# A change to a kernel

A Trainium2 kernel in raw Bass. Each change is traced through the code before it is run; then its result is given, and at the end why.

## The inputs

From the reference program:

~~~python
kernel_name = 'mk_decoder_preln_d1_seqx_r8_7953c6'
~~~

The reference program's inputs, by name, type and shape:

~~~text
x: float32 [32, 64, 512]
ctx_4096: float32 [32, 64, 512]
pos_BxS2: int32 [32, 64]
mask_BxSxS2_ik0: int32 [32, 64, 64]
L0_attn_w_qkv: float32 [768, 512]
L0_attn_b_qkv: float32 [768]
L0_attn_w_dense: float32 [512, 512]
L0_attn_b_dense: float32 [512]
L0_xattn_Wq: float32 [512, 4096]
L0_xattn_Wk: float32 [512, 1024]
L0_xattn_Wv: float32 [512, 1024]
L0_xattn_Wo: float32 [4096, 512]
L0_ffn_gate_q: int32 [1792, 512]
L0_ffn_gate_s: float32 [1792, 4]
L0_ffn_up_q: int32 [1792, 512]
L0_ffn_up_s: float32 [1792, 4]
L0_ffn_down_q: int32 [512, 1792]
L0_ffn_down_s: float32 [512, 14]
~~~

## The kernel

This version passes the check below. Parts that the changes do not touch are left out, as marked.

~~~python
from contextlib import ExitStack
import numpy as np
import concourse.bass as bass
from concourse import mybir
F32 = mybir.dt.float32
F32R = mybir.dt.float32r
F16 = mybir.dt.float16
I32 = mybir.dt.int32
U8 = mybir.dt.uint8
ALU = mybir.AluOpType
ACT = mybir.ActivationFunctionType
AX_X = mybir.AxisListType.X
P = 128
B, S, D = 32, 64, 512
T = B * S
TILES = T // P
GROUP = 4
GROUPS = TILES // GROUP
GT = GROUP * P
KT = D // P
G = 8
HPG = 4
HD_SELF, HD_X = 16, 128
SCALE_SELF = 1.0 / HD_SELF
SCALE_X = float(np.float32(1.0) / np.sqrt(np.float32(HD_X)))
FILL_SELF = float(np.finfo(np.float32).min)
FILL_X = -1.0e9 / SCALE_X
MAX_POS = 512
FF = 1792
FCH = FF // 256
EPS = 1e-5
class Signal:
    def __init__(self, nc, ctx, name, per=0, step=1, base=0):
        self.sem = ctx.enter_context(nc.semaphore(name))
        self.per, self.step, self.base = per, step, base
    def at(self, turn, n):
        value = (turn * self.per + n + 1 + self.base) * self.step
# ... lines 38 to 47 stand in the diff
    def __getitem__(self, use):
        return self.banks[self.order.index(use) % len(self.banks)]
    def last_reads(self, turn, use):
        n = self.order.index(use) - len(self.banks)
        if n >= 0:
            return [(signal.sem, signal.at(turn, event)) for signal, event in self.readers(self.order[n])]
        return [(signal.sem, signal.at(turn, -1)) for old in self.order[-len(self.banks):] for signal, _ in self.readers(old)]
CONSTS = 7
def settle(eng, m):
    eng.sem_inc(m["settled"][eng.engine].sem, 1)
def split3(nc, out, wh, wl, xh, xl, first, last):
    nc.tensor.matmul(out, wh, xh, start=first, stop=False)
    nc.tensor.matmul(out, wh, xl, start=False, stop=False)
    return nc.tensor.matmul(out, wl, xh, start=False, stop=last)
def build(nc, io, out):
    KB = 1024
    BASE = 2 * KB
    outer = ExitStack()
    with outer:
        names = {}
        def at(name, kb, shape, dt):
            n = 1
            for s in shape:
                n *= s
            assert BASE + kb * KB + n * mybir.dt.size(dt) <= 229368, name
            names[name] = (kb, n)
            return nc.alloc_sbuf_tensor_at(name, [P, n], dt, offset=int(BASE + kb * KB))
        XR, XT, WR, ER, FR = 0, 32, 96, 128, 160
        x_res = at("x_res", XR, [TILES * D], F32)
        ident = at("ident", FR, [P], F32)
        small = at("small", FR + 0.5, [128], F32)
        mask8 = at("mask8", FR + 1, [B * S], U8)
        cosx = at("cosx", FR + 3, [T], F32)
        sinx = at("sinx", FR + 11, [T], F32)
        F0 = FR + 19
# ... lines 83 to 106 left out
        consts_in = Signal(nc, outer, "consts_in", step=16)
        settled = {e.engine: Signal(nc, outer, n) for e, n in ((nc.gpsimd, "settled_pool"), (nc.vector, "settled_dve"))}
        with ExitStack() as ctx:
# ... lines 110 to 120 left out
            loaded = Signal(nc, ctx, "setup_loaded", step=16)
            pos_in = Signal(nc, ctx, "pos_in", step=16)
            mask_in = Signal(nc, ctx, "mask_in", step=16)
            x_in = Signal(nc, ctx, "x_in", step=16)
            w_in = [Signal(nc, ctx, f"w_in{r}", step=16) for r in range(RING)]
            w_hi = Signal(nc, ctx, "w_hi")
            w_lo = Signal(nc, ctx, "w_lo")
            poss = Signal(nc, ctx, "pos_ready")
            oh = Signal(nc, ctx, "onehot_ready")
            tabp = Signal(nc, ctx, "tables_in_psum")
            cosd = Signal(nc, ctx, "cos_ready")
            sind = Signal(nc, ctx, "sin_ready")
            dve = Signal(nc, ctx, "stats_step")
            rt = Signal(nc, ctx, "sqrt_ready")
# ... lines 135 to 137 left out
            for k2 in range(2):
                chunks.append((tabv[:, 2 * k2:2 * k2 + 2, :], (2, 256), tab_h[:, k2 * 512:k2 * 512 + 512],
                               tab_l[:, k2 * 512:k2 * 512 + 512]))
            for k in range(KT):
                for h in range(2):
                    c = k * 1024 + h * 512
                    chunks.append((io["w_qkv"][k * P:(k + 1) * P, h * 512:(h + 1) * 512], None,
                                   wqk_h[:, c:c + 512], wqk_l[:, c:c + 512]))
            chunks.append((io["w_qkv"].rearrange("(k p) n -> p k n", p=P)[:, :, 1024:1152], (KT, P),
                           wv_h[:, :], wv_l[:, :]))
            for k in range(KT):
                chunks.append((io["w_dense"][k * P:(k + 1) * P, :], None,
                               wd_h[:, k * D:(k + 1) * D], wd_l[:, k * D:(k + 1) * D]))
            assert len(chunks) == NCH
# ... lines 152 to 165 left out
            def _(act):
# ... lines 167 to 173 left out
                for b in range(2):
                    act.dma_start(mask_i[b * S:(b + 1) * S, :].rearrange("q (b k) -> q b k", k=S),
                                  io["mask"].rearrange("b q k -> q b k")).then_inc(mask_in.sem, 16)
# ... lines 177 to 235 left out
                                             start=(k == 0), stop=False)
                            last = nc.tensor.matmul(psT[m][:, :], tab_l[:, c:c + P], onehot[:, k * 512:(k + 1) * 512],
                                                    start=False, stop=(k == 3))
                        last.then_inc(tabp.sem, 1)
        self_attention(nc, at, io, locals())
        cross_keys_values(nc, at, io, locals())
        cross_attention(nc, at, io, locals())
        feed_forward(nc, at, io, out, locals())
def self_attention(nc, at, io, m):
    WR, XT, ER, A0 = m["WR"], m["XT"], m["ER"], m["A0"]
    wqk_h, wqk_l, wd_h, wd_l, wv_h, wv_l = (m[n] for n in ("wqk_h", "wqk_l", "wd_h", "wd_l", "wv_h", "wv_l"))
    xr, mv, rstd, stats, ident = m["xr"], m["mv"], m["rstd"], m["stats"], m["ident"]
    xt_h = at("xta_h", XT + 16, [KT * GT], F32R)
    xt_l = at("xta_l", XT + 24, [KT * GT], F32R)
    ct_h = at("cta_h", XT + 32, [2 * KT * P], F32R)
    ct_l = at("cta_l", XT + 36, [2 * KT * P], F32R)
    on = at("ona", XT + 40, [GROUP * D], F32)
    r16 = {n: at(n, A0 + 4 * i, [4 * GT], F16) for i, n in enumerate(("qa_h", "qa_l", "ka_h", "ka_l"))}
    A1 = A0 + 16
    t1 = at("t1a", A1, [2 * GT], F32)
    sw = at("swa", A1 + 4, [2 * GT], F32)
    va_h = at("va_h", A1 + 8, [GT], F16)
    va_l = at("va_l", A1 + 9, [GT], F16)
    v32 = at("v32a", A1 + 10, [GT], F32)
    xn = at("xna", A1 + 12, [2 * D], F32)
    sums = at("sums_a", A1 + 16, [32], F32)
    rinv = at("rinv_a", A1 + 16.25, [32], F32)
    mx = at("mx_a", A1 + 16.5, [4 * 8], F32)
    qm_h = at("qm_h", ER, [2 * 2048], F16)
    qm_l = at("qm_l", ER + 8, [2 * 2048], F16)
    pr = at("pr_a", ER + 16, [4 * 512], F32)
    pt_h = at("pta_h", ER + 24, [4 * 512], F16)
    pt_l = at("pta_l", ER + 28, [4 * 512], F16)
    with ExitStack() as ctx:
# ... lines 270 to 276 stand in the diff
        s_qp = sig("a_proj_psum", 8)
        s_sw, s_t1, s_t2, s_r = sig("a_swapped", 8), sig("a_cos_term", 8), sig("a_sin_term", 8), sig("a_roped", 8)
        s_rh, s_rl = sig("a_roped_hi", 8), sig("a_roped_lo", 8)
        s_qmh, s_qml = sig("a_q_masked_hi", 8), sig("a_q_masked_lo", 8)
        s_S = sig("a_scores_psum", 16)
        s_fill, s_pred, s_mx, s_sub = sig("a_filled", 16), sig("a_causal", 16), sig("a_max", 16), sig("a_less_max", 16)
        s_exp, s_sum, s_T = sig("a_exp", 16), sig("a_sum", 16), sig("a_pT_psum", 16)
        s_ph, s_pl, s_O = sig("a_pT_hi", 16), sig("a_pT_lo", 16), sig("a_o_psum", 16)
        s_ri, s_on = sig("a_inv_sum", 8), sig("a_o_normal", 8)
# ... lines 286 to 331 stand in the diff
            return steps
        def readers(kind, n):
            return {"lnT": (s_xl, n), "v": (s_v32, n), "proj": (s_t1, n), "dense": (s_cl, n), "y": (s_xr, n)}[kind]
        class Products:
            def __init__(self, i):
                self.turn = i
                self.uses = [x for x in turn_steps(i) if x[0] in ("lnT", "v", "proj", "dense", "y")]
            def __getitem__(self, use):
                return psQ[self.uses.index(use) % 2]
            def last_reads(self, use):
                n = self.uses.index(use) - 2
                if n >= 0:
                    kind, event, ahead = self.uses[n]
                    signal, event = readers(kind, event)
                    return [(signal.sem, signal.at(self.turn + ahead, event))]
                return [(s_t1.sem, s_t1.at(self.turn + 1, -1)), (s_cl.sem, s_cl.at(self.turn, -1)),
                        (s_xr.sem, s_xr.at(self.turn, -1))]
        def program(eng, step):
            def turn(i):
                bank = Products(i)
                for kind, n, ahead in turn_steps(i):
                    step(i + ahead, kind, n, bank, (kind, n, ahead))
            turn(-1)
            with eng.Fori(0, GROUPS - 1) as i:
                turn(i)
            turn(GROUPS - 1)
        COL = lambda t, hp, b: ((t * 2 + hp) * 2 + b) * S
        @block.tensor
        def _(pe):
            start(pe, s_xp, s_vp, s_qp, s_S, s_T, s_O, s_cp, s_Y)
            def step(i, kind, n, bank, use):
                if kind in ("lnT", "v", "proj", "dense", "y"):
                    for read, value in bank.last_reads(use):
                        pe.wait_ge(read, value)
                if kind == "lnT":
                    pe.wait_ge(s_xn.sem, s_xn.at(i, n))
                    for k in range(KT):
                        c = (n % 2) * D + k * P
                        last = nc.tensor.transpose(bank[use][:, k * P:(k + 1) * P], xn[:, c:c + P], ident[:, :])
                    last.then_inc(s_xp.sem, 1)
                if kind == "v":
                    pe.wait_ge(s_xl.sem, s_xl.at(i, 3))
                    for t in range(4):
                        for k in range(KT):
                            c = k * GT + t * P
                            last = split3(nc, bank[use][:, t * P:(t + 1) * P], xt_h[:, c:c + P], xt_l[:, c:c + P],
                                          wv_h[:, k * P:(k + 1) * P], wv_l[:, k * P:(k + 1) * P], k == 0, k == KT - 1)
                    last.then_inc(s_vp.sem, 1)
                if kind == "proj":
                    for k in range(KT):
                        c = k * 1024 + (n % 2) * 512 + (n // 2) * P
                        last = split3(nc, bank[use][:, :], wqk_h[:, c:c + P], wqk_l[:, c:c + P],
                                      xt_h[:, k * GT:(k + 1) * GT], xt_l[:, k * GT:(k + 1) * GT], k == 0, k == KT - 1)
                    last.then_inc(s_qp.sem, 1)
                if kind == "score":
                    j, u, g, ring = n // 4, n // 2 % 2, n % 2, n // 2 % 2
                    pe.wait_ge(s_qmh.sem, s_qmh.at(i, n // 2))
# ... lines 389 to 395 stand in the diff
                                q = ring * 2048 + (t * 2 + b) * 512 + (4 * g + 2 * hp) * S
                                kk = j * GT + (2 * u + t) * P + b * S
                                last = split3(nc, psS[n % 2][:, COL(t, hp, b):COL(t, hp, b) + S],
                                              qm_h[:, q:q + P], qm_l[:, q:q + P],
                                              r16["ka_h"][:, kk:kk + S], r16["ka_l"][:, kk:kk + S], True, True)
# ... lines 401 to 407 stand in the diff
                    last.then_inc(s_T.sem, 1)
                if kind == "pv":
                    j, u, g = n // 4, n // 2 % 2, n % 2
                    pe.wait_ge(s_pl.sem, s_pl.at(i, n))
# ... lines 412 to 418 stand in the diff
                                rows = slice(b * S, (b + 1) * S)
                                o = ((t * 2 + g) * 2 + hp) * HD_SELF
                                c = (n % 4) * 512 + (t * 2 + hp) * P
                                vc = (2 * u + t) * P + (2 * j + g) * HD_SELF
                                last = split3(nc, psO[b][:, o:o + HD_SELF], pt_h[rows, c:c + P], pt_l[rows, c:c + P],
                                              va_h[rows, vc:vc + HD_SELF], va_l[rows, vc:vc + HD_SELF], True, True)
                    last.then_inc(s_O.sem, 1)
                if kind == "dense":
                    pe.wait_ge(s_on.sem, s_on.at(i, 6 + n // 2))
                    src = on[:, n * D:(n + 1) * D].rearrange("p (b g c) -> p b g c", b=2, g=2)
                    for gh in range(2):
                        for b in range(2):
                            dst = bank[use][:, gh * 256:(gh + 1) * 256].rearrange("p (h t) -> p h t", h=2)
                            last = nc.tensor.transpose(dst[:, :, b * S:(b + 1) * S], src[:, b, gh, :], ident[:, :])
                    last.then_inc(s_cp.sem, 1)
                if kind == "y":
                    pe.wait_ge(s_cl.sem, s_cl.at(i, n))
                    for k in range(KT):
                        c = (n % 2) * 512 + k * P
                        last = split3(nc, bank[use][:, :], ct_h[:, c:c + P], ct_l[:, c:c + P],
                                      wd_h[:, k * D:(k + 1) * D], wd_l[:, k * D:(k + 1) * D], k == 0, k == KT - 1)
                    last.then_inc(s_Y.sem, 1)
            program(pe, step)
        def mask_heads(engine_op, half, qm, n):
            j, u, ring = n // 2, n % 2, n % 2
            src = r16[half][:, j * GT + u * 256:j * GT + (u + 1) * 256].rearrange("p (c q) -> p c q", q=S)
            dst = qm[:, ring * 2048:(ring + 1) * 2048].rearrange("p (c h q) -> p c h q", h=8, q=S)
            for h in range(8):
                last = engine_op(dst[:, :, h, :], src, m["hmask"][:, h:h + 1])
            return last
        @block.scalar
        def _(act):
            start(act, s_xh, s_vh, s_sw, s_rh, s_exp, s_ph, s_ch, s_qml)
            def step(i, kind, n, bank, use):
                if kind == "lnT":
                    act.wait_ge(s_xp.sem, s_xp.at(i, n))
                    act.wait_ge(s_qp.sem, s_qp.at(i, -1))
                    dst = xt_h[:, :].rearrange("p (k t) -> p k t", k=KT)[:, :, n * P:(n + 1) * P]
                    nc.scalar.activation(dst, bank[use][:, :].rearrange("p (k t) -> p k t", k=KT), ACT.Copy).then_inc(s_xh.sem, 1)
                if kind == "v_split":
                    act.wait_ge(s_v32.sem, s_v32.at(i, 0))
                    act.wait_ge(s_O.sem, s_O.at(i, -1))
# ... lines 461 to 467 stand in the diff
                if kind == "rope":
                    o, j = (n % 2) * GT, n // 2
                    dst = r16["qa_h" if n % 2 == 0 else "ka_h"]
                    act.wait_ge(s_r.sem, s_r.at(i, n))
                    act.wait_ge(s_S.sem, s_S.at(i - 1, 4 * j + 3))
                    act.wait_ge(s_qmh.sem, s_qmh.at(i - 1, 2 * j + 1))
# ... lines 474 to 480 stand in the diff
                    o = (n % 4) * 512
                    act.wait_ge(s_sub.sem, s_sub.at(i, n))
                    nc.scalar.activation(pr[:, o:o + 512], pr[:, o:o + 512], ACT.Exp, scale=SCALE_SELF).then_inc(s_exp.sem, 1)
# ... lines 484 to 494 stand in the diff
        @block.gpsimd
        def _(pool):
            start(pool, s_bd, s_r, s_fill, s_sub)
            def step(i, kind, n, bank, use):
                if kind == "lnT":
                    pool.wait_ge(s_xn.sem, s_xn.at(i, n))
                    settle(pool, m)
                    nc.gpsimd.tensor_tensor(xr(i * 4 + n), xr(i * 4 + n), m["bd_row"][:, :], ALU.add).then_inc(s_bd.sem, 1)
                if kind == "rope":
                    o = (n % 2) * GT
                    pool.wait_ge(s_t1.sem, s_t1.at(i, n))
                    pool.wait_ge(s_t2.sem, s_t2.at(i, n))
# ... lines 507 to 514 stand in the diff
                    o = (n % 4) * 512
                    pool.wait_ge(s_mx.sem, s_mx.at(i, n))
                    v3 = pr[:, o:o + 512].rearrange("p (c k) -> p c k", k=S)
                    mb = mx[:, (n % 4) * 8:(n % 4) * 8 + 8].rearrange("p (c k) -> p c k", k=1).to_broadcast([P, 8, S])
                    nc.gpsimd.tensor_tensor(v3, v3, mb, ALU.subtract).then_inc(s_sub.sem, 1)
            program(pool, step)
        @block.vector
        def _(v):
# ... lines 523 to 529 stand in the diff
                                            ALU.subtract, ALU.mult).then_inc(s_xn.sem, 1)
                if kind == "ln_lo":
                    v.wait_ge(s_xh.sem, s_xh.at(i, n))
                    hi = xt_h[:, :].rearrange("p (k t) -> p k t", k=KT)[:, :, n * P:(n + 1) * P]
                    lo = xt_l[:, :].rearrange("p (k t) -> p k t", k=KT)[:, :, n * P:(n + 1) * P]
                    nc.vector.tensor_tensor(lo, bank["lnT", n, 1][:, :].rearrange("p (k t) -> p k t", k=KT), hi.bitcast(F32),
                                            ALU.subtract).then_inc(s_xl.sem, 1)
                if kind == "v32":
                    v.wait_ge(s_vp.sem, s_vp.at(i, 0))
                    bb = m["bv_row"][:, :].rearrange("p (t c) -> p t c", t=1).to_broadcast([P, 4, P])
                    nc.vector.tensor_tensor(v32[:, :].rearrange("p (t c) -> p t c", t=4),
                                            bank["v", 0, 1][:, :].rearrange("p (t c) -> p t c", t=4), bb,
                                            ALU.add).then_inc(s_v32.sem, 1)
                if kind == "v_split":
                    v.wait_ge(s_vh.sem, s_vh.at(i, 0))
                    nc.vector.tensor_tensor(va_l[:, :], v32[:, :], va_h[:, :], ALU.subtract).then_inc(s_vl.sem, 1)
                if kind == "rope":
                    o = (n % 2) * GT
                    j = n // 2
                    bias = (m["q_b"], m["k_b"])[n % 2][:, j:j + 1]
                    bias_s = (m["q_bs"], m["k_bs"])[n % 2][:, j:j + 1]
# ... lines 551 to 557 stand in the diff
                                                   ALU.add, ALU.mult).then_inc(s_t2.sem, 1)
                if kind == "rope_lo":
                    o, jj = (n % 2) * GT, slice(n // 2 * GT, (n // 2 + 1) * GT)
                    v.wait_ge(s_rh.sem, s_rh.at(i, n))
                    if n % 2 == 0:
                        v.wait_ge(s_qml.sem, s_qml.at(i - 1, n + 1))
                    hi, lo = ("qa_h", "qa_l") if n % 2 == 0 else ("ka_h", "ka_l")
# ... lines 565 to 571 stand in the diff
                    o = (n % 4) * 512
                    v.wait_ge(s_S.sem, s_S.at(i, n))
                    v.wait_ge(s_fill.sem, s_fill.at(i, n))
                    cm = m["causal"][:, :].rearrange("p (c k) -> p c k", c=1).to_broadcast([P, 8, S])
                    v3 = pr[:, o:o + 512].rearrange("p (c k) -> p c k", k=S)
# ... lines 577 to 595 stand in the diff
                if kind == "split_pT":
                    o = (n % 4) * 512
                    v.wait_ge(s_ph.sem, s_ph.at(i, n))
                    nc.vector.tensor_tensor(pt_l[:, o:o + 512], psP[n % 2][:, :], pt_h[:, o:o + 512],
                                            ALU.subtract).then_inc(s_pl.sem, 1)
                if kind == "norm":
                    j, u, ring = n // 2, n % 2, n % 2
                    v.wait_ge(s_O.sem, s_O.at(i, 2 * n + 1))
                    v.wait_ge(s_ri.sem, s_ri.at(i, n))
                    v.wait_ge(s_cp.sem, s_cp.at(i, -1))
                    for b in range(2):
                        rb = rinv[:, ring * 16:(ring + 1) * 16].rearrange("p (t b c x) -> p t b c x", t=2, b=2, x=1)[:, :, b, :, :]
                        dst = on[:, 2 * u * D:(2 * u + 2) * D].rearrange("p (t b j c) -> p t b j c", t=2, b=2, j=4)[:, :, b, j, :]
                        last = nc.vector.tensor_tensor(dst.rearrange("p t (c d) -> p t c d", d=HD_SELF),
                                                       psO[b][:, 0:128].rearrange("p (t c d) -> p t c d", t=2, d=HD_SELF),
                                                       rb.to_broadcast([P, 2, 4, HD_SELF]), ALU.mult)
                    last.then_inc(s_on.sem, 1)
                if kind == "dense":
                    c = (n % 2) * 512
                    v.wait_ge(s_ch.sem, s_ch.at(i, n))
                    nc.vector.tensor_tensor(ct_l[:, c:c + 512], bank[use][:, :], ct_h[:, c:c + 512].bitcast(F32),
                                            ALU.subtract).then_inc(s_cl.sem, 1)
                if kind == "y":
                    v.wait_ge(s_Y.sem, s_Y.at(i, n))
                    v.wait_ge(s_bd.sem, s_bd.at(i, n))
                    nc.vector.tensor_tensor(xr(i * 4 + n), bank[use][:, :], xr(i * 4 + n), ALU.add).then_inc(s_xr.sem, 1)
                    v.wait_ge(s_xr.sem, s_xr.at(i, n))
                    nc.vector.bn_stats(stats[:, bass.ds((i * 4 + n) * 6, 6)], xr(i * 4 + n)).then_inc(s_st.sem, 1)
            program(v, step)
            v.wait_ge(s_st.sem, s_st.at(0, TILES - 1))
def cross_keys_values(nc, at, io, m):
    WR, XT, ER, F0 = m["WR"], m["XT"], m["ER"], m["F0"]
    cosx, sinx, ident, kscr, vscr = m["cosx"], m["sinx"], m["ident"], m["kscr"], m["vscr"]
    wk_h = at("wkx_h", WR, [G * KT * P], F32R)
    wk_l = at("wkx_l", WR + 16, [G * KT * P], F32R)
# ... lines 631 to 641 left out
    with ExitStack() as ctx:
        ps = [ctx.enter_context(nc.psum_tensor(f"psK{n}", [P, 512], F32)) for n in range(4)]
        def sig(name, per, step=1):
            return Signal(nc, ctx, name, per, step, base=1)
# ... lines 646 to 649 left out
        s_kp, s_sw, s_t1, s_t2, s_r = sig("k_psum", 8), sig("k_swapped", 8), sig("k_cos_term", 8), sig("k_sin_term", 8), sig("k_roped", 8)
        s_rh, s_rl = sig("k_hi", 8), sig("k_lo", 8)
# ... lines 652 to 655 left out
        steps = [("ct", t) for t in range(4)]
        for n in range(8):
            steps += [("k", n), ("v", n)]
        order = steps
# ... lines 660 to 664 left out
        for g in range(G):
            src = io["wk"].rearrange("(k p) n -> p k n", p=P)[:, :, g * P:(g + 1) * P]
            chunks.append((src, KT, wk_h[:, g * 512:(g + 1) * 512], wk_l[:, g * 512:(g + 1) * 512]))
        for c in range(2 * KT):
            src = io["wv"][(c // 2) * P:(c // 2 + 1) * P, (c % 2) * 512:(c % 2 + 1) * 512]
            chunks.append((src, 1, wv_h[:, c * 512:(c + 1) * 512], wv_l[:, c * 512:(c + 1) * 512]))
        st = lambda c: stage[:, (c % RING) * 512:(c % RING + 1) * 512]
        @block.sync
        def _(sp):
            start(sp, *c_in, *w_in, *s_ko, *s_vo)
            def load_ctx(tile, t):
                sp.dma_start(cin[:, t * D:(t + 1) * D], io["ctx"][bass.ds(tile * P, P), :]).then_inc(c_in[t].sem, 16)
# ... lines 677 to 682 left out
            def turn(i, more):
                for kind, n in steps:
# ... lines 685 to 687 left out
                    if kind == "k":
                        sp.wait_ge(s_rl.sem, s_rl.at(i, n))
# ... lines 690 to 696 left out
            with sp.Fori(0, GROUPS - 1) as i:
                turn(i, True)
            turn(GROUPS - 1, False)
# ... lines 700 to 703 left out
        def _(pool):
            start(pool, s_t2)
            with pool.Fori(0, GROUPS) as i:
                for kind, n in steps:
# ... lines 708 to 714 left out
        def _(act):
# ... lines 716 to 719 left out
            with act.Fori(0, GROUPS) as i:
                for kind, n in steps:
# ... lines 722 to 727 left out
                    if kind == "k":
                        o = (n % 2) * GT
                        act.wait_ge(s_kp.sem, s_kp.at(i, n))
                        act.wait_ge(s_r.sem, s_r.ring(i, n, 2))
                        nc.scalar.activation(sw[0:64, o:o + GT], bank[kind, n][64:128, :], ACT.Copy)
                        nc.scalar.activation(sw[64:128, o:o + GT], bank[kind, n][0:64, :], ACT.Copy).then_inc(s_sw.sem, 1)
                    if kind == "v":
# ... lines 735 to 738 left out
                        act.wait_ge(s_r.sem, s_r.at(i, n))
# ... lines 740 to 743 left out
        def _(v):
            start(v, w_lo, s_cl, s_t1, s_r, s_rl)
# ... lines 746 to 748 left out
            with v.Fori(0, GROUPS) as i:
                for kind, n in steps:
# ... lines 751 to 756 left out
                    if kind == "k":
                        o = (n % 2) * GT
                        v.wait_ge(s_sw.sem, s_sw.at(i, n))
                        v.wait_ge(s_rl.sem, s_rl.ring(i, n, 2))
                        nc.vector.tensor_tensor(t1[:, o:o + GT], bank[kind, n][:, :], cosx[:, bass.ds(i * GT, GT)],
                                                ALU.mult).then_inc(s_t1.sem, 1)
                    if kind == "v":
# ... lines 764 to 766 left out
                        nc.vector.tensor_tensor(t1[:, o:o + GT], t1[:, o:o + GT], sw[:, o:o + GT], ALU.add).then_inc(s_r.sem, 1)
                        v.wait_ge(s_rh.sem, s_rh.at(i, n))
                        v.wait_ge(s_r.sem, s_r.at(i, n))
                        nc.vector.tensor_tensor(ks[:, 2 * o + GT:2 * o + 2 * GT], t1[:, o:o + GT], ks[:, 2 * o:2 * o + GT],
                                                ALU.subtract).then_inc(s_rl.sem, 1)
        @block.tensor
        def _(pe):
            start(pe, s_cp, s_kp, s_vp)
            with pe.Fori(0, GROUPS) as i:
                for kind, n in steps:
# ... lines 777 to 799 left out
def normalise_and_transpose(nc, ctx, m, xt_h, xt_l, xn, banks, tag):
    mv, rstd, stats, ident, xr = m["mv"], m["rstd"], m["stats"], m["ident"], m["xr"]
    names = ("var", "sqrt", "rstd", "xn", "xnT_psum", "xT_hi", "xT_lo")
    s_var, s_sq, s_rs, s_xn, s_xp, s_xh, s_xl = (Signal(nc, ctx, f"{tag}_{n}", 4) for n in names)
# ... lines 804 to 806 left out
    def vector(v):
# ... lines 808 to 814 left out
        for n in range(TILES + 1):
            if n < TILES:
                if n >= 2:
                    v.wait_ge(s_xp.sem, s_xp.at(0, n - 2))
# ... lines 819 to 824 left out
    def scalar(act):
        act.wait_ge(s_var.sem, TILES + 1)
        nc.scalar.activation(rstd[:, :], rstd[:, :], ACT.Sqrt).then_inc(s_sq.sem, 1)
        for n in range(TILES):
            act.wait_ge(s_xp.sem, s_xp.at(0, n))
            nc.scalar.activation(halves(xt_h, n, 0), banks[n % R][:, :].rearrange("p (k t) -> p k t", k=KT),
                                 ACT.Copy).then_inc(s_xh.sem, 1)
    def tensor(pe):
        for n in range(TILES):
# ... lines 834 to 839 left out
            last.then_inc(s_xp.sem, 1)
        pe.wait_ge(s_xl.sem, s_xl.at(0, TILES - 1))
    return vector, scalar, tensor
def cross_attention(nc, at, io, m):
# ... lines 844 to 861 left out
    with ExitStack() as ctx:
        ps = [ctx.enter_context(nc.psum_tensor(f"psX{n}", [P, 512], F32)) for n in range(8)]
        psQ, psS, psP, psO, psY = ps[0:2], ps[2], ps[3], ps[4:6], ps[6:8]
        def sig(name, per, step=1):
            return Signal(nc, ctx, name, per, step, base=1)
# ... lines 867 to 869 left out
        s_qp, s_sw, s_t1, s_t2, s_r = (sig(f"x_{n}", 16) for n in ("q_psum", "q_swapped", "q_cos_term", "q_sin_term", "q_roped"))
        s_rh, s_rl = sig("x_q_hi", 16), sig("x_q_lo", 16)
        s_S, s_fill, s_pred, s_mx, s_sub, s_exp = (sig(f"x_{n}", 8) for n in ("scores", "filled", "kept", "max", "less_max", "exp"))
        s_sum, s_ri, s_nm, s_T, s_pt, s_O = (sig(f"x_{n}", 8) for n in ("sum", "inv_sum", "normal", "pT_psum", "pT", "oT_psum"))
        s_oh, s_ol = sig("x_oT_hi", 16), sig("x_oT_lo", 8)
        s_Y, s_xr, s_st = sig("x_out_psum", 16), sig("x_residual", 16), sig("x_stats", 16)
        ln_v, ln_a, ln_p = normalise_and_transpose(nc, ctx, m, xt_h, xt_l, xn, psQ + [psS, psP], "x_ln")
        block = ctx.enter_context(nc.Block())
        def section(tg, more):
            nxt = tg + 1
            out = [("w2", tg, 0), ("N", tg, 1), ("q", nxt, 0), ("w2", tg, 1), ("T", tg, 0), ("q", nxt, 1),
                   ("w2", tg, 2), ("rope", nxt, 0), ("PV", tg, 0), ("w2", tg, 3), ("q", nxt, 2), ("T", tg, 1),
                   ("rope", nxt, 1), ("q", nxt, 3), ("rope", nxt, 2), ("PV", tg, 1), ("Y", tg, 0),
                   ("rope", nxt, 3), ("w1", tg, 0), ("Y", tg, 1), ("w1", tg, 1), ("Y", tg, 2), ("w1", tg, 2),
                   ("w1", tg, 3), ("S", nxt, 0), ("Y", tg, 3), ("S", nxt, 1), ("N", nxt, 0)]
            return [s for s in out if (s[1] < GROUPS or more) and (s[0] != "w2" or tg == 0)
                    and (s[0] != "w1" or (tg == GROUPS - 2 and more))]
        def program(eng, step, prologue):
            prologue()
            for h in range(HPG):
                step(-1, "q", GROUPS, h, True)
                step(-1, "rope", GROUPS, h, True)
            for kind, n in (("S", 0), ("S", 1), ("N", 0)):
                step(-1, kind, GROUPS, n, True)
            def turn(i, more):
# ... lines 895 to 897 left out
            with eng.Fori(0, G - 1) as i:
                turn(i, True)
            turn(G - 1, False)
# ... lines 901 to 905 left out
        def _(sp):
# ... lines 907 to 925 left out
            def turn(i, more):
                for tg in range(GROUPS):
# ... lines 928 to 935 left out
                    if tg < GROUPS - 1 or more:
                        sp.wait_ge(s_O.sem, s_O.at(i, 2 * tg - 1))
# ... lines 938 to 941 left out
            with sp.Fori(0, G - 1) as i:
                turn(i, True)
            turn(G - 1, False)
        @block.tensor
        def _(pe):
            start(pe, s_qp, s_S, s_T, s_O, s_Y)
            def step(i, kind, tg, n, more):
# ... lines 949 to 958 left out
                if kind == "S":
                    j, u = s_event(i, tg, n)
                    if n == 0:
                        pe.wait_ge(s_rl.sem, s_rl.at(j, 2 * u + 3))
                        pe.wait_ge(kv_in[tg % 2].sem, kv_in[tg % 2].at(j, 2 * (u // 4) + 1))
                    pe.wait_ge(s_pred.sem, s_pred.at(j, u - 1))
# ... lines 965 to 972 left out
                    last.then_inc(s_S.sem, 1)
                if kind == "T":
# ... lines 975 to 980 left out
                    last.then_inc(s_T.sem, 1)
                if kind == "PV":
# ... lines 983 to 991 left out
                    last.then_inc(s_O.sem, 1)
                if kind == "Y":
# ... lines 994 to 1002 left out
                    last.then_inc(s_Y.sem, 1)
            program(pe, step, lambda: ln_p(pe))
        def split_hi(act, turn, load, dst, c):
            act.wait_ge(w_in[c].sem, w_in[c].at(turn, load))
            nc.scalar.activation(dst[:, c * 512:(c + 1) * 512], stage[:, c * 512:(c + 1) * 512], ACT.Copy).then_inc(w_hi.sem, 1)
        def split_lo(v, turn, load, hi, lo, c):
            v.wait_ge(w_hi.sem, w_hi.at(turn, load * RING + c))
# ... lines 1010 to 1012 left out
        def _(act):
            start(act, w_hi, s_sw, s_rh, s_exp, s_pt, s_oh)
            def step(i, kind, tg, n, more):
# ... lines 1016 to 1018 left out
                if kind == "w2":
                    act.wait_ge(s_Y.sem, s_Y.at(i, -1))
                    split_hi(act, i, 1, w2_h, n)
                if kind == "q":
# ... lines 1023 to 1025 left out
                    act.wait_ge(s_r.sem, s_r.at(j, e - 2))
                    nc.scalar.activation(sw[0:64, o:o + GT], psQ[n % 2][64:128, :], ACT.Copy)
                    nc.scalar.activation(sw[64:128, o:o + GT], psQ[n % 2][0:64, :], ACT.Copy).then_inc(s_sw.sem, 1)
                if kind == "rope":
                    j, e = q_event(i, tg, n)
                    act.wait_ge(s_r.sem, s_r.at(j, e))
                    if not (type(i) is int and i < 0):
                        act.wait_ge(s_S.sem, s_S.at(i, 2 * (tg - 1) - 1))
# ... lines 1034 to 1036 left out
                if kind == "S":
                    j, u = s_event(i, tg, n)
                    act.wait_ge(s_sub.sem, s_sub.at(j, u))
                    nc.scalar.activation(pr[:, n * 512:(n + 1) * 512], pr[:, n * 512:(n + 1) * 512], ACT.Exp,
                                         scale=SCALE_X).then_inc(s_exp.sem, 1)
                if kind == "T":
                    u = 2 * tg + n
                    act.wait_ge(s_T.sem, s_T.at(i, u))
                    act.wait_ge(s_O.sem, s_O.at(i, max(u - 2, -1)))
                    nc.scalar.activation(pt[:, n * 512:(n + 1) * 512], psP[:, :], ACT.Copy).then_inc(s_pt.sem, 1)
                if kind == "PV":
                    u = 2 * tg + n
                    act.wait_ge(s_O.sem, s_O.at(i, u))
                    act.wait_ge(s_Y.sem, s_Y.at(i, 4 * tg - 1))
# ... lines 1051 to 1059 left out
        def _(pool):
            start(pool, s_t2, s_fill, s_sub)
            def step(i, kind, tg, n, more):
# ... lines 1063 to 1068 left out
                if kind == "S":
                    j, u = s_event(i, tg, n)
                    pool.wait_ge(s_T.sem, s_T.ring(j, u, 2))
# ... lines 1072 to 1076 left out
                    nc.gpsimd.tensor_tensor(v3, v3, mb, ALU.subtract).then_inc(s_sub.sem, 1)
            program(pool, step, lambda: None)
        @block.vector
        def _(v):
            start(v, w_lo, s_t1, s_r, s_rl, s_pred, s_mx, s_sum, s_ri, s_nm, s_ol, s_xr, s_st)
            def step(i, kind, tg, n, more):
# ... lines 1083 to 1086 left out
                if kind == "q":
# ... lines 1088 to 1090 left out
                    v.wait_ge(s_rl.sem, s_rl.at(j, e - 2))
                    nc.vector.tensor_tensor(t1[:, o:o + GT], psQ[n % 2][:, :], cosx[:, c:c + GT], ALU.mult).then_inc(s_t1.sem, 1)
                if kind == "rope":
# ... lines 1094 to 1097 left out
                    nc.vector.tensor_tensor(t1[:, o:o + GT], t1[:, o:o + GT], sw[:, o:o + GT], ALU.add).then_inc(s_r.sem, 1)
# ... lines 1099 to 1102 left out
                    v.wait_ge(s_r.sem, s_r.at(j, e))
                    nc.vector.tensor_tensor(lo, t1[:, o:o + GT].rearrange("p (c q) -> p c q", q=S), hi,
                                            ALU.subtract).then_inc(s_rl.sem, 1)
                if kind == "S":
# ... lines 1107 to 1110 left out
                    v.wait_ge(s_S.sem, s_S.at(j, u))
                    v.wait_ge(s_fill.sem, s_fill.at(j, u))
                    settle(v, m)
                    nc.vector.copy_predicated(p4(pr[:, n * 512:(n + 1) * 512]), mk, p4(psS[:, :])).then_inc(s_pred.sem, 1)
                    v.wait_ge(s_pred.sem, s_pred.at(j, u))
                    v.wait_ge(s_sub.sem, s_sub.ring(j, u, 2))
                    nc.vector.tensor_reduce(mx[:, n * 8:n * 8 + 8], pr[:, n * 512:(n + 1) * 512].rearrange("p (c k) -> p c k", k=S),
                                            AX_X, ALU.max).then_inc(s_mx.sem, 1)
                if kind == "N":
# ... lines 1120 to 1122 left out
                    nc.vector.tensor_reduce(sums[:, n * 8:n * 8 + 8], v3, AX_X, ALU.add).then_inc(s_sum.sem, 1)
                    v.wait_ge(s_sum.sem, s_sum.at(j, u))
                    nc.vector.reciprocal(rinv[:, n * 8:n * 8 + 8], sums[:, n * 8:n * 8 + 8]).then_inc(s_ri.sem, 1)
                    v.wait_ge(s_ri.sem, s_ri.at(j, u))
# ... lines 1127 to 1138 left out
                if kind == "Y":
                    y = tg * 4 + n
                    v.wait_ge(s_Y.sem, s_Y.at(i, y))
# ... lines 1142 to 1151 left out
def feed_forward(nc, at, io, out, m):
# ... lines 1153 to 1166 left out
    with ExitStack() as ctx:
        ps = [ctx.enter_context(nc.psum_tensor(f"psF{n}", [P, 512], F32)) for n in range(8)]
        psG, psU, psY = ps[0:2], ps[2:4], ps[4:6]
        def sig(name, per, step=1):
            return Signal(nc, ctx, name, per, step, base=1)
# ... lines 1172 to 1174 left out
        s_Y, s_xr = sig("f_out_psum", 16), sig("f_residual", 16)
        s_out = Signal(nc, ctx, "stored", 0, 16)
# ... lines 1177 to 1188 left out
        def program(eng, step, prologue):
# ... lines 1190 to 1192 left out
            def turn(i, more):
# ... lines 1194 to 1196 left out
            with eng.Fori(0, FCH - 1) as i:
                turn(i, True)
            turn(FCH - 1, False)
# ... lines 1200 to 1232 left out
        def _(pe):
            start(pe, s_gp, s_up, s_Y)
            def step(i, kind, tg, n, more):
# ... lines 1236 to 1246 left out
                if kind == "Y":
# ... lines 1248 to 1256 left out
                    last.then_inc(s_Y.sem, 1)
            program(pe, step, lambda: ln_p(pe))
        @block.scalar
        def _(act):
            start(act, w_hi, s_sg, s_hh)
            def split_hi(turn, chunks):
                for c in chunks:
                    act.wait_ge(w_32.sem, w_32.at(turn, c))
                    nc.scalar.activation(halves(c)[0], w32[:, (c % 2) * 512:(c % 2 + 1) * 512], ACT.Copy).then_inc(w_hi.sem, 1)
            def step(i, kind, tg, n, more):
# ... lines 1267 to 1269 left out
                if kind == "wd":
                    act.wait_ge(s_Y.sem, s_Y.at(i, 15))
                    split_hi(i + 1, range(4, NCH))
                if kind == "gu":
# ... lines 1274 to 1279 left out
                    if not (type(i) is int and i < 0):
                        act.wait_ge(s_Y.sem, s_Y.at(i, 4 * (tg - 1) - 1))
# ... lines 1282 to 1288 left out
        def _(v):
            start(v, w_32, w_lo, s_h, s_hl, s_xr)
            def dequantise(turn, chunks):
                for c in chunks:
                    sl, w = slice(c * 512, (c + 1) * 512), w32[:, (c % 2) * 512:(c % 2 + 1) * 512]
                    v.wait_ge(w_in[c].sem, w_in[c].at(turn, 1))
                    if c >= 2:
                        v.wait_ge(w_lo.sem, w_lo.at(turn, c - 2))
                    nc.vector.tensor_tensor(w, q_st[:, sl], s_st[:, sl], ALU.mult).then_inc(w_32.sem, 1)
                    v.wait_ge(w_hi.sem, w_hi.at(turn, c))
                    hi, lo = halves(c)
                    nc.vector.tensor_tensor(lo, w, hi.bitcast(F32), ALU.subtract).then_inc(w_lo.sem, 1)
            def step(i, kind, tg, n, more):
# ... lines 1302 to 1315 left out
                if kind == "Y":
                    y = tg * 4 + n
                    v.wait_ge(s_Y.sem, s_Y.at(i, y))
# ... lines 1319 to 1323 left out
def kernel(**inputs):
# ... lines 1325 to 1342 left out
    def angles(n, dim, base):
        inv = np.float32(1.0) / np.float32(base) ** (np.arange(0, dim, 2, dtype=np.float32) / np.float32(dim))
# ... lines 1345 to 1351 left out
    arrays = {
        "x": a["x"].reshape(T, D), "ctx": a["ctx_4096"].reshape(T, D), "pos": a["pos_BxS2"].reshape(T),
        "mask": a["mask_BxSxS2_ik0"], "w_qkv": a["L0_attn_w_qkv"].T[:, rows], "b_v": b[v_rows],
# ... lines 1355 to 1369 left out
~~~

## The check

Each version is built for the chip and then run in the instruction-level simulator with its race detector on. The run must end, and the outputs must be finite and agree with the reference within bounds. A version can fail by a data race, a semaphore race, a deadlock, NaN or inf, wrong values, a read of memory that it has not written, or a refusal by the build. The simulator fills memory that was never written with NaN and refuses most reads of bytes that still belong to an earlier tile.

## Change 1, to the kernel above

~~~diff
--- before.py
+++ after.py
@@ -38,10 +38,13 @@
         return max(value, self.base * self.step) if type(value) is int else value
     def ring(self, turn, n, slots):
         return self.at(turn, max(n - slots, -1))
+    def back(self, turn, n, slots):
+        assert self.base >= slots
+        return self.at(turn, n - slots)
 def start(eng, *signals):
     for signal in signals:
-        assert signal.base == 1
-        eng.sem_inc(signal.sem, signal.step)
+        assert signal.base > 0
+        eng.sem_inc(signal.sem, signal.base * signal.step)
 class Banks:
     def __init__(self, banks, order, readers):
         self.banks, self.order, self.readers = banks, order, readers
@@ -270,7 +273,7 @@
         ps = [ctx.enter_context(nc.psum_tensor(f"psA{n}", [P, 512], F32)) for n in range(8)]
         psQ, psS, psP, psO = ps[0:2], ps[2:4], ps[4:6], ps[6:8]
         def sig(name, per):
-            return Signal(nc, ctx, name, per, base=1)
+            return Signal(nc, ctx, name, per, base=4)
         s_xn, s_xp, s_xh, s_xl = sig("a_xn", 4), sig("a_xnT_psum", 4), sig("a_xT_hi", 4), sig("a_xT_lo", 4)
         s_bd = sig("a_bias_added", 4)
         s_vp, s_v32, s_vh, s_vl = sig("a_v_psum", 1), sig("a_v", 1), sig("a_v_hi", 1), sig("a_v_lo", 1)
@@ -286,46 +289,39 @@
         s_cp, s_ch, s_cl = sig("a_oT_psum", 4), sig("a_oT_hi", 4), sig("a_oT_lo", 4)
         s_Y, s_xr, s_st = sig("a_dense_psum", 4), sig("a_residual", 4), sig("a_stats", 4)
         block = ctx.enter_context(nc.Block())
-        PROJ = {7: 0, 8: 1, 9: 2, 10: 3, 12: 4, 13: 5, 14: 6, 15: 7}
+        UNITS, FIRST = 16, 5
+        LN, LN_T, LN_LO = (5, 5, 6, 7), (6, 6, 7, 8), (7, 7, 8, 9)
+        PROJ = (10, 11, 12, 13, 14, 15, 17, 18)
         steps = []
-        for s in range(21):
-            own = lambda kind, n, last=15: steps.append((kind, n, 0)) if 0 <= n <= last else None
-            nxt = lambda kind, n: steps.append((kind, n, 1))
-            if s >= 4 and s % 2 == 0:
-                own("norm", s // 2 - 2, 7)
-            own("turn", s - 1)
-            if s + 1 >= 1:
-                own("fill", s + 1)
-                own("score", s + 1)
-            own("split_pT", s - 2)
-            own("softmax", s)
-            own("sum", s - 1)
-            own("pv", s - 2)
-            if s % 2 == 0:
-                own("mask", s // 2 + 1, 7)
-            if s - 1 in PROJ:
-                nxt("rope", PROJ[s - 1])
-            if s - 2 in PROJ:
-                nxt("rope_lo", PROJ[s - 2])
-            if 2 <= s <= 5:
-                nxt("ln_lo", s - 2)
-            if s <= 3:
-                nxt("ln", s)
-            if 1 <= s <= 4:
-                nxt("lnT", s - 1)
-            if s == 6:
-                nxt("v", 0)
-            if s == 7:
-                nxt("v32", 0)
-            if s in PROJ:
-                nxt("proj", PROJ[s])
+        for s in range(FIRST, FIRST + UNITS):
+            def unit(kind, lag, count=UNITS, every=1):
+                for ahead in range(2):
+                    n, off = divmod(s - ahead * UNITS - lag, every)
+                    if off == 0 and 0 <= n < count:
+                        steps.append((kind, n, ahead))
+            unit("norm", 4, 8, 2)
+            unit("turn", 1)
+            unit("fill", -1)
+            unit("score", -1)
+            unit("split_pT", 2)
+            unit("softmax", 0)
+            unit("sum", 1)
             if s == 18:
-                nxt("v_split", 0)
-                nxt("mask", 0)
-                nxt("fill", 0)
-                nxt("score", 0)
-            own("dense", s - 16, 3)
-            own("y", s - 17, 3)
+                steps.append(("v_split", 0, 1))
+            unit("pv", 2)
+            unit("mask", -2, 8, 2)
+            steps += [("rope", n, 1) for n in range(8) if PROJ[n] + 1 == s]
+            steps += [("rope_lo", n, 1) for n in range(8) if PROJ[n] + 2 == s]
+            steps += [("ln_lo", n, 1) for n in range(4) if LN_LO[n] == s]
+            steps += [("ln", n, 1) for n in range(4) if LN[n] == s]
+            steps += [("lnT", n, 1) for n in range(4) if LN_T[n] == s]
+            if s == 9:
+                steps.append(("v", 0, 1))
+            if s == 10:
+                steps.append(("v32", 0, 1))
+            steps += [("proj", n, 1) for n in range(8) if PROJ[n] == s]
+            unit("dense", 16, 4)
+            unit("y", 17, 4)
         def turn_steps(i):
             if type(i) is int:
                 return [x for x in steps if x[2] == (1 if i < 0 else 0)]
@@ -389,7 +385,7 @@
                     pe.wait_ge(s_qml.sem, s_qml.at(i, n // 2))
                     if n % 4 == 0:
                         pe.wait_ge(s_rl.sem, s_rl.at(i, 2 * j + 1))
-                    pe.wait_ge(s_pred.sem, s_pred.ring(i, n, 2))
+                    pe.wait_ge(s_pred.sem, s_pred.back(i, n, 2))
                     for t in range(2):
                         for hp in range(2):
                             for b in range(2):
@@ -401,7 +397,7 @@
                     last.then_inc(s_S.sem, 1)
                 if kind == "turn":
                     pe.wait_ge(s_exp.sem, s_exp.at(i, n))
-                    pe.wait_ge(s_pl.sem, s_pl.ring(i, n, 2))
+                    pe.wait_ge(s_pl.sem, s_pl.back(i, n, 2))
                     for c in range(4):
                         last = nc.tensor.transpose(psP[n % 2][:, c * P:(c + 1) * P],
                                                    pr[:, (n % 4) * 512 + c * P:(n % 4) * 512 + (c + 1) * P], ident[:, :])
@@ -412,7 +408,7 @@
                     if n == 0:
                         pe.wait_ge(s_vl.sem, s_vl.at(i, 0))
                     if g == 0:
-                        pe.wait_ge(s_on.sem, s_on.ring(i, n // 2, 1))
+                        pe.wait_ge(s_on.sem, s_on.back(i, n // 2, 1))
                     for t in range(2):
                         for hp in range(2):
                             for b in range(2):
@@ -461,7 +457,7 @@
                     nc.scalar.activation(va_h[:, :], v32[:, :], ACT.Copy).then_inc(s_vh.sem, 1)
                 if kind == "proj":
                     act.wait_ge(s_qp.sem, s_qp.at(i, n))
-                    act.wait_ge(s_r.sem, s_r.ring(i, n, 2))
+                    act.wait_ge(s_r.sem, s_r.back(i, n, 2))
                     o = (n % 2) * GT
                     nc.scalar.activation(sw[0:64, o:o + GT], bank[use][64:128, :], ACT.Copy)
                     nc.scalar.activation(sw[64:128, o:o + GT], bank[use][0:64, :], ACT.Copy).then_inc(s_sw.sem, 1)
@@ -474,7 +470,7 @@
                     nc.scalar.activation(dst[:, j * GT:(j + 1) * GT], t1[:, o:o + GT], ACT.Copy).then_inc(s_rh.sem, 1)
                 if kind == "mask":
                     act.wait_ge(s_rl.sem, s_rl.at(i, n // 2 * 2))
-                    act.wait_ge(s_S.sem, s_S.at(i, max(2 * n - 3, -1)))
+                    act.wait_ge(s_S.sem, s_S.at(i, 2 * n - 3))
                     mask_heads(lambda dst, src, h: nc.scalar.activation(dst, src, ACT.Copy, scale=h), "qa_l", qm_l, n
                                ).then_inc(s_qml.sem, 1)
                 if kind == "softmax":
@@ -484,11 +480,11 @@
                 if kind == "turn":
                     o = (n % 4) * 512
                     act.wait_ge(s_T.sem, s_T.at(i, n))
-                    act.wait_ge(s_O.sem, s_O.ring(i, n, 4))
+                    act.wait_ge(s_O.sem, s_O.back(i, n, 4))
                     nc.scalar.activation(pt_h[:, o:o + 512], psP[n % 2][:, :], ACT.Copy).then_inc(s_ph.sem, 1)
                 if kind == "dense":
                     act.wait_ge(s_cp.sem, s_cp.at(i, n))
-                    act.wait_ge(s_Y.sem, s_Y.ring(i, n, 2))
+                    act.wait_ge(s_Y.sem, s_Y.back(i, n, 2))
                     c = (n % 2) * 512
                     nc.scalar.activation(ct_h[:, c:c + 512], bank[use][:, :], ACT.Copy).then_inc(s_ch.sem, 1)
             program(act, step)
@@ -507,8 +503,8 @@
                     nc.gpsimd.tensor_tensor(t1[:, o:o + GT], t1[:, o:o + GT], sw[:, o:o + GT], ALU.add).then_inc(s_r.sem, 1)
                 if kind == "fill":
                     o = (n % 4) * 512
-                    pool.wait_ge(s_T.sem, s_T.ring(i, n, 4))
-                    pool.wait_ge(s_sum.sem, s_sum.ring(i, n, 4))
+                    pool.wait_ge(s_T.sem, s_T.back(i, n, 4))
+                    pool.wait_ge(s_sum.sem, s_sum.back(i, n, 4))
                     settle(pool, m)
                     nc.gpsimd.memset(pr[:, o:o + 512], FILL_SELF).then_inc(s_fill.sem, 1)
                 if kind == "softmax":
@@ -523,7 +519,7 @@
             start(v, s_xn, s_xl, s_v32, s_vl, s_t1, s_t2, s_rl, s_qmh, s_pred, s_mx, s_sum, s_pl, s_ri, s_on, s_cl, s_xr, s_st)
             def step(i, kind, n, bank, use):
                 if kind == "ln":
-                    v.wait_ge(s_xp.sem, s_xp.ring(i, n, 2))
+                    v.wait_ge(s_xp.sem, s_xp.back(i, n, 2))
                     mcol = mv[:, bass.ds((i * 4 + n) * 2, 1)]
                     rcol = rstd[:, bass.ds(i * 4 + n, 1)]
                     nc.vector.tensor_scalar(xn[:, (n % 2) * D:(n % 2 + 1) * D], xr(i * 4 + n), mcol, rcol,
@@ -551,7 +547,7 @@
                     b3 = lambda tab: tab[:, :].rearrange("p (c s) -> p c s", c=1).to_broadcast([P, 8, S])
                     r3 = lambda ap: ap.rearrange("p (c s) -> p c s", s=S)
                     v.wait_ge(s_sw.sem, s_sw.at(i, n))
-                    v.wait_ge(s_rl.sem, s_rl.ring(i, n, 2))
+                    v.wait_ge(s_rl.sem, s_rl.back(i, n, 2))
                     nc.vector.scalar_tensor_tensor(r3(t1[:, o:o + GT]), r3(bank["proj", n, 1][:, :]), bias, b3(m["cos_a"]),
                                                    ALU.add, ALU.mult).then_inc(s_t1.sem, 1)
                     nc.vector.scalar_tensor_tensor(r3(sw[:, o:o + GT]), r3(sw[:, o:o + GT]), bias_s, b3(m["sin_a"]),
@@ -565,7 +561,7 @@
                     nc.vector.tensor_tensor(r16[lo][:, jj], t1[:, o:o + GT], r16[hi][:, jj], ALU.subtract).then_inc(s_rl.sem, 1)
                 if kind == "mask":
                     v.wait_ge(s_rl.sem, s_rl.at(i, n // 2 * 2))
-                    v.wait_ge(s_S.sem, s_S.at(i, max(2 * n - 3, -1)))
+                    v.wait_ge(s_S.sem, s_S.at(i, 2 * n - 3))
                     mask_heads(lambda dst, src, h: nc.vector.tensor_scalar(dst, src, h, None, ALU.mult), "qa_h", qm_h, n
                                ).then_inc(s_qmh.sem, 1)
                 if kind == "softmax":
@@ -577,19 +573,19 @@
                     settle(v, m)
                     nc.vector.copy_predicated(v3, cm, psS[n % 2][:, :].rearrange("p (c k) -> p c k", k=S)).then_inc(s_pred.sem, 1)
                     v.wait_ge(s_pred.sem, s_pred.at(i, n))
-                    v.wait_ge(s_sub.sem, s_sub.ring(i, n, 4))
+                    v.wait_ge(s_sub.sem, s_sub.back(i, n, 4))
                     nc.vector.tensor_reduce(mx[:, (n % 4) * 8:(n % 4) * 8 + 8], v3, AX_X, ALU.max).then_inc(s_mx.sem, 1)
                 if kind == "sum":
                     j, u, g, ring = n // 4, n // 2 % 2, n % 2, n // 2 % 2
                     v.wait_ge(s_exp.sem, s_exp.at(i, n))
                     if g == 0:
-                        v.wait_ge(s_ri.sem, s_ri.ring(i, n // 2, 2))
+                        v.wait_ge(s_ri.sem, s_ri.back(i, n // 2, 2))
                     dst = sums[:, ring * 16:(ring + 1) * 16].rearrange("p (t g c) -> p t g c", t=2, g=2)[:, :, g, :]
                     src = pr[:, (n % 4) * 512:(n % 4 + 1) * 512].rearrange("p (t c k) -> p t c k", t=2, k=S)
                     nc.vector.tensor_reduce(dst, src, AX_X, ALU.add).then_inc(s_sum.sem, 1)
                     if g == 1:
                         v.wait_ge(s_sum.sem, s_sum.at(i, n))
-                        v.wait_ge(s_on.sem, s_on.ring(i, n // 2, 2))
+                        v.wait_ge(s_on.sem, s_on.back(i, n // 2, 2))
                         nc.vector.reciprocal(rinv[:, ring * 16:(ring + 1) * 16].rearrange("p (t b c) -> p t c b", t=2, b=2),
                                              sums[:, ring * 16:(ring + 1) * 16].rearrange("p (t c b) -> p t c b", t=2, b=2)
                                              ).then_inc(s_ri.sem, 1)
~~~

### Trace

1. Hunks in order.
   - `Signal.back` is added. `start` asserts `base > 0` and increments by `base * step`.
   - `sig` in `self_attention` goes from base 1 to base 4, for every `a_*` semaphore.
   - The step list is rebuilt: `s` runs 5 to 20, `unit(kind, lag, count, every)` places a kind in this turn or the next, with new `PROJ`, `LN`, `LN_T` and `LN_LO` tables. This reorders all four engine programs and the use order of `psQ`.
   - PE: `s_pred`, `s_pl` and `s_on` waits go from `ring` to `back` (`psS`, `psP`, `psO`).
   - ACT: `s_r`, `s_O`, `s_Y` go to `back`; `mask` drops its `max`.
   - Pool: `s_T`, `s_sum` go to `back` (`pr`, four slots).
   - DVE: `s_xp`, `s_rl`, `s_sub`, `s_ri`, `s_on` go to `back`; `mask` drops its `max`.

2. Base change. `at` gives `(turn*per + n + 1 + base)*step`, clamped for a Python int to `base*step`. With base 4, turn 0, n = -2 gives 3, clamped to 4, which `start` supplies by one increment of 4. The final `s_st.at(0, TILES-1)` is 16+4 = 20, equal to 4 plus 16 increments. Other sections keep base 1, so their `start` still adds `step`. Every `a_*` signal used in the printed waits appears in one of the four `start` lists. Closed.

3. `back` values. Can `at(turn, n - slots)` name the wrong event across a turn border? It is right if slots divides per. `s_pred`, `s_pl`: 16 and 2. `s_O`, `s_T`, `s_sum`, `s_sub`: 16 and 4. `s_r`, `s_rl`: 8 and 2. `s_ri`: 8 and 2. `s_on`: 8 with 1 and 2. `s_Y`, `s_xp`: 4 and 2. For `score` 0 of turn 1, `back` gives 16-2+1+4 = 19, the count after `pred` 14 of turn 0, the last user of `psS[0]`. The assertion needs base >= slots, and 4 >= 4 holds. For `mask` 0, `2*n-3` = -3 names score 13 of the turn before, the last reader of `qm` ring 0. These close.

4. Coverage of the units. Softmax (lag 0): this turn s=5..15 gives n=5..15, next turn s=16..20 gives n=0..4. Score and fill (lag -1): own n=6..15, next n=0..5. Turn: own 4..15, next 0..3. `pv` and `split_pT`: own 3..15, next 0..2. Norm: s=6..18 gives 1..7, s=20 gives next 0. Mask: s=6..12 gives 4..7, s=14..20 gives next 0..3. Dense: s=16..19. y: s=17..20. Each event occurs once when prologue, loop and last turn are joined.

5. Inputs of the early units. Is `mask` 0 of the next turn at s=14 ready? It needs `s_rl` 0, at `PROJ[0]+2` = 12. `score` 0 at s=15 needs `s_rl` 1, at 13. `score` 4 at s=19 needs `s_rl` 3 at 15 and mask 2 at 18. `v_split` at s=18 waits `s_O.at(i, -1)`, whose last increment is `pv` 15 at s=17; it is listed before `pv` 0 of the next turn, which waits `s_vl`. `va_h` and `va_l` are protected.

6. r16 reuse. ACT `rope` n of the next turn waits `s_S.at(i - 1, 4*j + 3)`. For n=6, j=3, at s=18 this is score 15, issued at s=14. For n=4, j=2, at s=15 it is score 11, at s=10. No cycle here, and the buffers are still guarded.

7. `psQ` order, by list position. Within one `s` the appends are `proj`, then `dense`, then `y`. A loop turn's uses are:
   - 0..3 lnT 0..3, 4 v, 5..10 proj 0..5 (s=10..15)
   - 11 dense 0 (s=16)
   - 12 proj 6, 13 dense 1, 14 y 0 (s=17)
   - 15 proj 7, 16 dense 2, 17 y 1 (s=18)
   - 18 dense 3, 19 y 2 (s=19), 20 y 3 (s=20).

   In the old list every proj came by s=15 and its `rope` by s=16, before any `y`. Here proj 6 and proj 7 mix with dense and y.

8. Which wait does each mixed use take? `last_reads` uses `self.uses.index(use) - 2`. Proj 6 (12) waits on proj 5: `s_t1` 5, DVE `rope` 5 at s=16, fine. Dense 1 (13) waits on dense 0: `s_cl` 0, DVE at s=16, fine. y 0 (14) waits on use 12, proj 6: `readers` returns `(s_t1, 6)` with ahead 1, so PE waits `s_t1.at(i+1, 6)`. At i=0 that is 8+6+1+4 = 19.

9. Who makes that increment? Only DVE `rope` with n=6, `.then_inc(s_t1.sem, 1)`. It is listed by `PROJ[n] + 1 == s`, so at s=18. Does DVE reach s=18 without y 0? At the end of s=17 DVE runs kind `"y"`, n=0: `v.wait_ge(s_Y.sem, s_Y.at(i, n))`, at i=0 the value 0+0+1+4 = 5. `start` gave 4; the fifth increment is PE's `last.then_inc(s_Y.sem, 1)` of y 0.

10. Can another increment free either side? `s_Y` is incremented only by PE's `y`, and the prologue holds no `y` since it keeps only ahead 1. `s_t1` at that time holds 4 + 8 (turn 0, prologue) + 6 (rope 0..5 of turn 1) = 18, one short of 19. DVE executes its own stream in order and the wait sits in front of `rope` 6; the Trainium skill gives VectorE a strict FIFO queue. PE cannot pass its own `wait_ge` either. The cycle is PE y 0 → DVE rope 6 → DVE y 0 → PE y 0.

11. Does the first loop trip really have both? `eng.Fori(0, GROUPS - 1)` runs 3 trips, with a loop variable that is no Python int, so the full list applies. The line after the `int` branch of `turn_steps` is left out; ahead 0 and ahead 1 steps must both come from it for the loop to do its work. The s=18 pair repeats the pattern: y 1 (17) waits `s_t1` 7 from DVE at s=19, behind DVE's y 1 at s=18.

12. Work before the stop: in the prologue, lnT 2 waits `s_xl` 0 at s=7, with DVE `ln_lo` 0 also at s=7 and no earlier DVE wait on lnT 2. `ln` 2 at s=6 waits `s_xp` 0, which needs only `ln` 0. The prologue can finish, and the ordered `back` waits show no race ahead of the loop.

13. Weighing. The slot counts and the seed of 4 are sound. The bank order is not: a `psQ` use two places after proj 6 needs a DVE read that stands behind DVE's wait on that very use. This is certain on every schedule in the first loop trip, so the forecast is a hang.

Verdict before the run: it deadlocks (chance of passing: 3 in 100).

### Result

The version deadlocked.

~~~text
DeadlockException: Deadlock detected!
simulate(): machine quiescent with 6 timeline(s) still parked — deadlock:
  Core 0: DVE waits for PE, PE waits for DVE.
  The program has branches, so an instruction said to be still to come may never run.
  Core 0: DVE is stuck at I-4653 (EventSemaphore, just before kernel.py:617): a_dense_psum (Sem154) is 4 and must be >= 5. PE I-1918 (Matmult, kernel.py:64) would add 1, but comes 12 instructions after I-1906, where PE is stuck; 7 more instructions would add to it.
  Core 0: PE is stuck at I-1906 (EventSemaphore, just before kernel.py:62): a_cos_term (Sem131) is 18 and must be >= 19. DVE I-4450 (TensorScalarPtr, kernel.py:551) adds 1 on each pass of its loop, and DVE is stuck in that loop at I-4653; 7 more instructions would add to it.
  Core 0: SP is stuck at I-5101 (EventSemaphore): barrier_Pool_Activation_PE_DVE_SP_release (Sem97) is 0 and must be >= 1. PL I-5104 (EventSemaphore) would add 4, but comes 51 instructions after I-3872, where PL is stuck; 3 more instructions would add to it.
  Core 0: ACT is stuck at I-3391 (EventSemaphore, just before kernel.py:484): a_pT_psum (Sem145) is 21 and must be >= 22. PE I-880 (Matmult, kernel.py:402) adds 1 on each pass of its loop, and PE is stuck in that loop at I-1906; 27 more instructions would add to it.
  Core 0: PL is stuck at I-3872 (TensorTensor, kernel.py:515): a_max (Sem141) is 22 and must be >= 23. DVE I-4177 (TensorReduce, kernel.py:577) adds 1 on each pass of its loop, and DVE is stuck in that loop at I-4653; 26 more instructions would add to it.
~~~

## Trying a fix

Steps 7 to 10 found it: `a_cos_term` 18 of 19 is PE before y 0, waiting for rope 6; `a_dense_psum` 4 of 5 is DVE waiting for y 0. A repair must put bank uses in DVE's read order; moving only `proj` behind `y` does that.

~~~diff
--- before.py
+++ after.py
@@ -320,7 +320,7 @@
             if s == 10:
                 steps.append(("v32", 0, 1))
-            steps += [("proj", n, 1) for n in range(8) if PROJ[n] == s]
             unit("dense", 16, 4)
             unit("y", 17, 4)
+            steps += [("proj", n, 1) for n in range(8) if PROJ[n] == s]
         def turn_steps(i):
             if type(i) is int:
~~~

Uses 11 to 20 become dense 0, dense 1, y 0, proj 6, dense 2, y 1, proj 7, dense 3, y 2, y 3. y 1 and y 2 now wait for rope 6 and rope 7, which DVE lists before them at s=18 and s=19. proj 6 and proj 7 wait for dense 1 and dense 2, read before their ropes. Counts and space stay unchanged. The remaining risk is a race that the stop hid, through left-out lines or the narrower `back` waits; it looks small. Chance of passing: 90 in 100.

The patched version passed the check.

The run confirms the reordered list on every turn; the patched version was not run on a chip. The patch cures the cycle and keeps the change's tables, base and `back` waits. It gives up issuing proj 6 and proj 7 before the dense and y steps of their `s`: proj 6 now waits for the read of dense 1 instead of proj 5, and proj 7 for that of dense 2 instead of dense 1. The one moved line serves both projections. The try's "must" is stricter than the bank waits, which let two neighbouring uses be read in either order, as long as each use is read before the use two places later. The forecast's use order recounts correctly.

## Why change 1 failed

The rule comes from `last_reads`: a use may be issued only after the use two places back has been read, so that read must stand before the new use's read in DVE's list. Before the change every projection came by `s == 15` and its `rope` by `s == 16`, before the first y.

A chip would hang too: the waits are real, and the Trainium skill's page on debugging hangs names unsatisfiable semaphore waits as a cause (not run).

The trace in hindsight. Steps 8 to 10 decided it and hold. Step 11 is false in "The line after the `int` branch of `turn_steps` is left out": the kernel prints `return steps` there, so the first loop trip surely holds both kinds of step. That settles its one doubt from the code, and the stop inside the loop agrees. The use numbers 0 to 20 and the unit ranges recount correctly. Step 11's second stop, y 1 against `rope` 7, was not reached; in the patched version y 1 looks back at proj 6, so it is gone there. Step 12's finished prologue fits the counts.

To carry over. When a software-pipelined step list is reordered over rotating banks, recompute for each use which use its bank wait looks back at, and check that the releasing read stands, in its engine's list, before that engine's wait on the new use.
